# A change to a kernel

A Trainium2 kernel in Tile for eight cores. Each change is traced through the code before it is run; then its result is given, and at the end why.

## The inputs

From the reference program:

~~~python
kernel_name = 'mk_macaron_d2_jaxref_r8_f5cf4f'
~~~

The reference program's inputs, by name, type and shape, before any split over the cores:

~~~text
L0_attn_x: bfloat16 [16, 256, 128]
L0_attn_Wqa: bfloat16 [128, 64]
L0_attn_Wqb: bfloat16 [64, 128]
L0_attn_Wkva: bfloat16 [128, 32]
L0_attn_Wkvb: bfloat16 [32, 64]
L0_attn_Wout: bfloat16 [128, 128]
L0_attn_bout: bfloat16 [128]
L0_ffn_w_gate: bfloat16 [352, 128]
L0_ffn_w_up: bfloat16 [352, 128]
L0_ffn_w_down: bfloat16 [128, 352]
L1_attn_Wqkv: bfloat16 [128, 384]
L1_attn_bqkv: bfloat16 [384]
L1_attn_Wout: bfloat16 [128, 128]
L1_attn_bout: bfloat16 [128]
L1_ffn_router_w: bfloat16 [8, 128]
L1_ffn_w_gate: bfloat16 [8, 128, 512]
L1_ffn_w_up: bfloat16 [8, 128, 512]
L1_ffn_w_down: bfloat16 [8, 512, 128]
~~~

## The kernel

This version passes the check below.

~~~python
import numpy as np
from concourse import mybir
import concourse.bass as bass
F32 = mybir.dt.float32
F32R = mybir.dt.float32r
F16 = mybir.dt.float16
BF16 = mybir.dt.bfloat16
I16 = mybir.dt.int16
OP = mybir.AluOpType
ACT = mybir.ActivationFunctionType
AX = mybir.AxisListType
def input_shard_spec():
    r = ("core_a", "core_b", "hbm")
    return {"L0_attn_x": (r, None, None), "L0_ffn_w_gate": (r, None), "L0_ffn_w_up": (r, None)}
def _host_consts():
    d = 8
    inv_freq = (1.0 / 10000.0 ** (np.arange(0, d, 2, dtype=np.float32) / d)).astype(np.float32)
    t = np.arange(256, dtype=np.float32)
    fr = np.outer(t, inv_freq).astype(np.float32)
    cos, sin = np.cos(fr), np.sin(fr)
    tab = np.zeros((128, 2, 16), np.float32)
    for tt in range(2):
        c, s = cos[tt * 128:(tt + 1) * 128], sin[tt * 128:(tt + 1) * 128]
        tab[:, tt, 0:8:2] = c
        tab[:, tt, 1:8:2] = c
        tab[:, tt, 8:16:2] = -s
        tab[:, tt, 9:16:2] = s
    return tab.reshape(128, 32)
def kernel(tc, ins, outs):
    nc = tc.nc
    import ml_dtypes
    V, S, G, T = nc.vector, nc.scalar, nc.gpsimd, nc.tensor
    ident_d = nc.inline_tensor(np.eye(128, dtype=np.float32).astype(ml_dtypes.bfloat16), name="ident_c")
    identf_d = nc.inline_tensor(np.eye(128, dtype=np.float32), name="identf_c")
    identh_d = nc.inline_tensor(np.eye(128, dtype=np.float16), name="identh_c")
    rope_d = nc.inline_tensor(_host_consts(), name="rope_c")
    hm_d = nc.inline_tensor(np.repeat(np.eye(16, dtype=np.float32), 8, axis=0), name="hm_c")
    kk, qq = np.meshgrid(np.arange(128), np.arange(128), indexing="xy")
    NEG = -30000.0
    msk = np.zeros((128, 2, 128), np.float32)
    msk[:, 0, :] = np.where(kk > qq, NEG, 0.0)
    msk[:, 1, :] = np.where(kk < qq, NEG, 0.0)
    msk_d = nc.inline_tensor(msk.reshape(128, 256), name="mask_c")
    import contextlib
    st = contextlib.ExitStack()
    with st:
        cp = st.enter_context(tc.sbuf_pool(name="const", bufs=1))
        wk = st.enter_context(tc.sbuf_pool(name="work", bufs=1))
        ps = st.enter_context(tc.psum_pool(name="psum", bufs=2))
        def sb(shape, dt, name):
            return cp.tile(shape, dt, name=name)
        x_bf = sb([128, 4, 128], BF16, "x_bf")
        nc.sync.dma_start(out=x_bf[:], in_=ins["L0_attn_x"].rearrange("b (t p) e -> p (b t) e", p=128))
        wgu_n = sb([88, 128], BF16, "wgu_n")
        nc.scalar.dma_start(out=wgu_n[0:44], in_=ins["L0_ffn_w_gate"][:, :])
        nc.scalar.dma_start(out=wgu_n[44:88], in_=ins["L0_ffn_w_up"][:, :])
        identf = sb([128, 128], F32, "identf")
        nc.sync.dma_start(out=identf[:], in_=identf_d[:, :])
        wd_n = sb([128, 352], BF16, "wd_n")
        nc.sync.dma_start(out=wd_n[:], in_=ins["L0_ffn_w_down"][:, :])
        ident = sb([128, 128], BF16, "ident")
        nc.sync.dma_start(out=ident[:], in_=ident_d[:, :])
        identh = sb([128, 128], F16, "identh")
        nc.sync.dma_start(out=identh[:], in_=identh_d[:, :])
        rope = sb([128, 2, 16], F32, "rope")
        nc.sync.dma_start(out=rope[:], in_=rope_d[:, :].rearrange("p (t c) -> p t c", t=2))
        wqa = sb([128, 64], BF16, "wqa")
        nc.scalar.dma_start(out=wqa[:], in_=ins["L0_attn_Wqa"][:, :])
        wqb = sb([64, 128], BF16, "wqb")
        nc.scalar.dma_start(out=wqb[:], in_=ins["L0_attn_Wqb"][:, :])
        wkva = sb([128, 32], BF16, "wkva")
        nc.scalar.dma_start(out=wkva[:], in_=ins["L0_attn_Wkva"][:, :])
        wkvb = sb([32, 64], BF16, "wkvb")
        nc.scalar.dma_start(out=wkvb[:], in_=ins["L0_attn_Wkvb"][:, :])
        wo0 = sb([128, 128], BF16, "wo0")
        nc.sync.dma_start(out=wo0[:], in_=ins["L0_attn_Wout"][:, :])
        bo0 = sb([1, 128], BF16, "bo0")
        nc.sync.dma_start(out=bo0[:], in_=ins["L0_attn_bout"][None, :])
        wqkv1 = sb([128, 384], BF16, "wqkv1")
        nc.sync.dma_start(out=wqkv1[:], in_=ins["L1_attn_Wqkv"][:, :])
        bq1 = sb([1, 384], BF16, "bq1")
        nc.sync.dma_start(out=bq1[:], in_=ins["L1_attn_bqkv"][None, :])
        wo1 = sb([128, 128], BF16, "wo1")
        nc.sync.dma_start(out=wo1[:], in_=ins["L1_attn_Wout"][:, :])
        bo1 = sb([1, 128], BF16, "bo1")
        nc.sync.dma_start(out=bo1[:], in_=ins["L1_attn_bout"][None, :])
        rw = sb([8, 128], BF16, "rw")
        nc.sync.dma_start(out=rw[:], in_=ins["L1_ffn_router_w"][:, :])
        hmask = sb([128, 16], F32, "hmask")
        nc.sync.dma_start(out=hmask[:], in_=hm_d[:, :])
        maskt = sb([128, 2, 128], F32, "maskt")
        nc.sync.dma_start(out=maskt[:], in_=msk_d[:, :].rearrange("p (t c) -> p t c", t=2))
        mwg = sb([128, 8, 512], BF16, "mwg")
        mwu = sb([128, 8, 512], BF16, "mwu")
        mwd = sb([128, 8, 4, 128], BF16, "mwd")
        for h in range(2):
            es = slice(4 * h, 4 * h + 4)
            nc.sync.dma_start(out=mwg[:, es, :], in_=ins["L1_ffn_w_gate"][es].rearrange("e k f -> k e f"))
            nc.sync.dma_start(out=mwu[:, es, :], in_=ins["L1_ffn_w_up"][es].rearrange("e k f -> k e f"))
            nc.sync.dma_start(out=mwd[:, es], in_=ins["L1_ffn_w_down"][es].rearrange("e (c p) d -> p e c d", p=128))
        ones = sb([128, 512], BF16, "ones")
        V.memset(ones[:], 1.0)
        nhalf = sb([128, 4], F32, "nhalf")
        V.memset(nhalf[:], -0.5)
        zrow = sb([128, 512], BF16, "zrow")
        V.memset(zrow[:], 0.0)
        def bc(ap, n):
            return ap.unsqueeze(len(ap.shape)).to_broadcast(list(ap.shape) + [n])
        log = {}
        def note(key, ins):
            log.setdefault(key, []).append(ins)
        def after(x, y):
            tc.add_manual_dep(x.ins, y.ins.name, mybir.DependencyInfo(mybir.DependencyClass.NoSync, mybir.DependencyReason.DATA), reason="table order")
        def quant(src, dst, P, nb, tag, floor=1e-12, bufs=1, e1=V, e2=V):
            amax = wk.tile([128, nb], F32, name="q_amax", tag=tag + "a", bufs=bufs)[:P]
            note((tag, "first"), V.tensor_reduce(out=amax, in_=src, axis=AX.X, op=OP.max, apply_absolute_value=True))
            V.tensor_scalar(out=amax, in0=amax, scalar1=1.0 / 6.0, scalar2=floor, op0=OP.mult, op1=OP.max)
            inv = wk.tile([128, nb], F32, name="q_inv", tag=tag + "i", bufs=bufs)[:P]
            V.tensor_scalar(out=inv, in0=amax, scalar1=1.0 + 2.0 ** -16, scalar2=None, op0=OP.mult)
            V.reciprocal(out=inv, in_=inv)
            xn = wk.tile([128, nb, 16], F32, name="q_xn", tag={"wq2": "P1"}.get(tag, tag + "x"), bufs=bufs)[:P]
            e1.tensor_tensor(out=xn, in0=src, in1=bc(inv, 16), op=OP.mult)
            m = wk.tile([128, nb, 16], BF16, name="q_m", tag=tag + "m", bufs=1)[:P]
            V.tensor_scalar(out=m.bitcast(I16), in0=xn.bitcast(I16)[:, :, 1::2], scalar1=0x7F80, scalar2=None, op0=OP.bitwise_and)
            V.tensor_scalar(out=m, in0=m, scalar1=1.0, scalar2=96.0, op0=OP.max, op1=OP.mult)
            t = wk.tile([128, nb, 16], BF16, name="q_t", tag=tag + "t", bufs=1)[:P]
            V.tensor_tensor(out=t, in0=xn, in1=m, op=OP.add)
            V.tensor_tensor(out=t, in0=t, in1=m, op=OP.subtract)
            note((tag, "last"), e2.tensor_tensor(out=dst, in0=t, in1=bc(amax, 16), op=OP.mult))
        wgu_q = sb([88, 128], F32, "wgu_q")
        quant(wgu_n[:].rearrange("p (b k) -> p b k", k=16), wgu_q[:].rearrange("p (b k) -> p b k", k=16), 88, 8, "wq1")
        wmine = sb([128, 88], F32R, "wmine")
        pt = ps.tile([128, 88], F32, name="pt", tag="bigX", bufs=4)
        T.transpose(pt[:], wgu_q[:], identf[:88, :88])
        S.copy(out=wmine[:], in_=pt[:])
        wguT = sb([128, 8, 88], F32R, "wguT")
        wd_q = sb([128, 352], BF16, "wd_q")
        wdT = sb([128, 3, 128], BF16, "wdT")
        CH = [(0, 128), (128, 128), (256, 96)]
        w0 = sb([128, 192], F32R, "w0")
        wqaT = sb([64, 128], BF16, "wqaT")
        wkvaT = sb([32, 128], BF16, "wkvaT")
        bqc = sb([128, 2], F32, "bqc")
        bvb = sb([128, 128], BF16, "bvb")
        bout = sb([128, 2, 128], F32, "bout")
        rwT = sb([128, 8], BF16, "rwT")
        qpad = [sb([128, 2, 5, 4, 32], F16, f"qpad{b}") for b in range(2)]
        vaug0 = [sb([128, 2, 4, 9], F16, f"vaug0{b}") for b in range(2)]
        vaug1 = [sb([128, 2, 16, 9], F16, f"vaug1{b}") for b in range(2)]
        lall = sb([128, 4, 32], F32, "lall")
        def send_weights():
            with tc.collective(replica_groups=[list(range(8))], shared_outs=[wguT[:]], sems=1) as cc:
                (recv,) = cc.sems
                cc.remote_dma_broadcast_einops(wguT[:], wmine[:], remote_sem=recv, repeat="R p f -> S p R f")
                cc.wait_inc(recv, 16, acquire=[wguT[:]])
        def prep():
            quant(wd_n[:].rearrange("p (b k) -> p b k", k=16), wd_q[:].rearrange("p (b k) -> p b k", k=16), 128, 22, "wq2", e1=G, e2=G)
            for c, (o, n) in enumerate(CH):
                pt = ps.tile([128, 128], BF16, name="pt", tag="bigX", bufs=4)
                note("prep_pe", T.transpose(pt[:n, :], wd_q[:, o:o + n], ident[:]))
                S.copy(out=wdT[:n, c, :], in_=pt[:n, :])
            pt = ps.tile([128, 128], BF16, name="pt", tag="bigX", bufs=4)
            note("prep_pe", T.transpose(pt[:64, :], wqa[:], ident[:]))
            S.copy(out=wqaT[:], in_=pt[:64, :])
            pt = ps.tile([128, 128], BF16, name="pt", tag="bigX", bufs=4)
            note("prep_pe", T.transpose(pt[:32, :], wkva[:], ident[:]))
            S.copy(out=wkvaT[:], in_=pt[:32, :])
            pw = ps.tile([128, 512], F32, name="pw", tag="accX", bufs=1)
            note("prep_pe", T.matmul(pw[:, 0:128], wqaT[:], wqb[:], start=True, stop=True))
            S.copy(out=w0[:, 0:128], in_=pw[:, 0:128])
            pw = ps.tile([128, 512], F32, name="pw", tag="accX", bufs=1)
            note("prep_pe", T.matmul(pw[:, 0:64], wkvaT[:], wkvb[:], start=True, stop=True))
            S.copy(out=w0[:, 128:192].rearrange("p (c f) -> p f c", c=2), in_=pw[:, 0:64].rearrange("p (f c) -> p f c", c=2))
            pbq = ps.tile([128, 2], F32, name="pbq", tag="accY", bufs=1)
            for c in range(2):
                note("prep_pe", T.matmul(pbq[:, c:c + 1], bq1[:, c * 128:(c + 1) * 128], ones[0:1, 0:1], start=True, stop=True))
            S.copy(out=bqc[:], in_=pbq[:])
            pbv = ps.tile([128, 512], F32, name="pbv", tag="accY", bufs=1)
            note("prep_pe", T.matmul(pbv[:, 0:128], bq1[:, 256:384], ones[0:1, 0:128], start=True, stop=True))
            S.copy(out=bvb[:], in_=pbv[:, 0:128])
            pbo = ps.tile([128, 512], F32, name="pbo", tag="accY", bufs=1)
            note("prep_pe", T.matmul(pbo[:, 0:128], ones[0:1, 0:128], bo0[:], start=True, stop=True))
            S.copy(out=bout[:, 0, :], in_=pbo[:, 0:128])
            pbo = ps.tile([128, 512], F32, name="pbo", tag="accY", bufs=1)
            note("prep_pe", T.matmul(pbo[:, 0:128], ones[0:1, 0:128], bo1[:], start=True, stop=False))
            note("prep_pe", T.matmul(pbo[:, 0:128], bvb[:], wo1[:], start=False, stop=True))
            S.copy(out=bout[:, 1, :], in_=pbo[:, 0:128])
            pt = ps.tile([128, 128], BF16, name="pt", tag="bigX", bufs=4)
            note("prep_pe", T.transpose(pt[:, 0:8], rw[:], ident[:8, :8]))
            S.copy(out=rwT[:], in_=pt[:, 0:8])
            for b in range(2):
                G.memset(qpad[b][:], 0.0)
                G.memset(vaug0[b][:], 1.0)
                G.memset(vaug1[b][:], 1.0)
        def wt(shape, dt, name, b, bufs=1):
            return wk.tile(shape, dt, name=f"{name}{b}", tag=f"{name}{b}", bufs=bufs)
        cur = ["Y"]
        def big(shape, dt, name, lane=None):
            lane = lane or cur[0]
            return ps.tile(shape, dt, name=name, tag="big" + lane, bufs=4 if lane == "X" else 2)
        def acc(shape, dt, name, lane=None):
            return ps.tile(shape, dt, name=name, tag="acc" + (lane or cur[0]), bufs=1)
        def lnorm(xin, b, dt):
            stt = wt([128, 2, 6], F32, "ln_st", b)
            mv = wt([128, 2, 2], F32, "ln_mv", b)
            for i in range(2):
                note(("ln", b), V.bn_stats(out=stt[:, i, :], in_=xin[:, i, :]))
            for i in range(2):
                V.bn_aggr(out=mv[:, i, :], in_=stt[:, i, :])
            rs = wt([128, 2], F32, "ln_rs", b)
            V.tensor_scalar(out=rs[:], in0=mv[:, :, 1], scalar1=1e-5, scalar2=None, op0=OP.add)
            G.tensor_tensor(out=rs[:], in0=rs[:], in1=nhalf[:, 0:2], op=OP.pow)
            xn = wt([128, 2, 128], dt, "ln_xn" + ("f" if dt == F32 else "b"), b)
            for i in range(2):
                V.tensor_scalar(out=xn[:, i, :], in0=xin[:, i, :], scalar1=mv[:, i, 0:1], scalar2=rs[:, i:i + 1], op0=OP.subtract, op1=OP.mult)
            return xn
        def transp(src, b, f32):
            pt = big([128, 256], F32 if f32 else BF16, "ptx")
            for i in range(2):
                T.transpose(pt[:, i * 128:(i + 1) * 128], src[:, i, :], identf[:] if f32 else ident[:])
            o = wt([128, 256], F32R if f32 else BF16, "xT" + ("f" if f32 else "b"), b)
            S.copy(out=o[:], in_=pt[:])
            return o
        def ffn(b, xin, xout, lane1=None):
            xn = lnorm(xin, b, F32)
            yield
            xq = wt([128, 2, 128], F32, "xq", b)
            quant(xn[:].rearrange("p n (b k) -> p (n b) k", k=16), xq[:].rearrange("p n (b k) -> p (n b) k", k=16), 128, 16, f"qx{b}")
            yield
            xqT = transp(xq, b, True)
            h = wt([128, 2, 352], F32, "ffn_h", b)
            for i in range(2):
                g = big([128, 352], F32, "fg", i and lane1)
                T.matmul(g[:], xqT[:, i * 128:(i + 1) * 128], wguT[:, :, 0:44], start=True, stop=True)
                u = big([128, 352], F32, "fu", i and lane1)
                note(("fu", b), T.matmul(u[:], xqT[:, i * 128:(i + 1) * 128], wguT[:, :, 44:88], start=True, stop=True))
                th = wt([128, 352], F32, "ffn_t", b, 2)
                S.activation(out=th[:], in_=g[:], func=ACT.Tanh, scale=0.5)
                note(("fh", b), V.scalar_tensor_tensor(out=h[:, i, :], in0=th[:], scalar=1.0, in1=g[:], op0=OP.add, op1=OP.mult))
                V.tensor_tensor(out=h[:, i, :], in0=h[:, i, :], in1=u[:], op=OP.mult)
                yield
            hq = wt([128, 2, 352], BF16, "ffn_hq", b)
            hqT = wt([128, 2, 3, 128], BF16, "ffn_hqT", b)
            yb = acc([128, 2, 128], F32, "ffn_y")
            for i in range(2):
                quant(h[:, i].rearrange("p (b k) -> p b k", k=16), hq[:, i].rearrange("p (b k) -> p b k", k=16), 128, 22, f"qh{b}{i}", floor=2e-12, e1=G if b and i else V, e2=G if b and not i else V)
                pt = big([128, 512], BF16, "pth")
                for c, (o, n) in enumerate(CH):
                    T.transpose(pt[:n, c * 128:(c + 1) * 128], hq[:, i, o:o + n], ident[:])
                S.copy(out=hqT[:, i, 0:2, :], in_=pt[:, 0:256].rearrange("p (c t) -> p c t", c=2))
                S.copy(out=hqT[:96, i, 2, :], in_=pt[:96, 256:384])
                y = yb[:, i, :]
                for c, (o, n) in enumerate(CH):
                    T.matmul(y, hqT[:n, i, c, :], wdT[:n, c, :], start=(c == 0), stop=(c == 2))
                V.scalar_tensor_tensor(out=xout[:, i, :], in0=y, scalar=0.25, in1=xin[:, i, :], op0=OP.mult, op1=OP.add)
                yield
        def row_max(scores_for):
            mT = wk.tile([128, 4, 256], BF16, name="mT", tag="mT")
            for qb in range(2):
                mpad = wk.tile([128, 4, 4, 32], BF16, name="mpad", tag="mpad")
                V.memset(mpad[:], 0.0)
                mx = wk.tile([128, 4, 4], F32, name="mx", tag="mx")
                for i in range(4):
                    for j in range(4):
                        srow = wk.tile([128, 256], F32, name="srow", tag="srow", bufs=2)
                        nk = scores_for(qb, i, j, srow)
                        V.reduce_max(out=mx[:, i, j:j + 1], in_=srow[:, 0:nk], axis=AX.X)
                V.tensor_scalar(out=mpad[:, :, :, 0], in0=mx[:], scalar1=-1.0, scalar2=None, op0=OP.mult)
                pt = big([128, 512], BF16, "ptm")
                for i in range(4):
                    T.transpose(pt[:, i * 128:(i + 1) * 128], mpad[:, i].rearrange("p j d -> p (j d)"), ident[:])
                S.copy(out=mT[:, :, qb * 128:(qb + 1) * 128], in_=pt[:].rearrange("p (i q) -> p i q", i=4))
            return mT
        def out_proj(av, xb, xout, wo, b, slot):
            l = lall[:, slot, :]
            V.tensor_copy(out=l.rearrange("p (t h) -> p t h", t=2), in_=av[:, :, :, 8])
            r = wt([128, 32], F32, "rl", b)
            V.reciprocal(out=r[:], in_=l)
            O = wt([128, 2, 128], F16, "O", b)
            V.tensor_tensor(out=O[:].rearrange("p t (h d) -> p t h d", d=8), in0=av[:, :, :, 0:8], in1=bc(r[:].rearrange("p (t h) -> p t h", t=2), 8), op=OP.mult)
            pt = big([128, 256], F16, "pto", "Y")
            for t in range(2):
                T.transpose(pt[:, t * 128:(t + 1) * 128], O[:, t, :], identh[:])
            OT = wt([128, 256], F16, "OT", b)
            S.copy(out=OT[:], in_=pt[:])
            y = acc([128, 2, 128], F32, "yo", "Y")
            for t in range(2):
                T.matmul(y[:, t, :], OT[:, t * 128:(t + 1) * 128], wo[:], start=True, stop=True)
            V.tensor_tensor(out=xout, in0=y[:], in1=xb[:], op=OP.add)
        def attn0(b, xin, xout, safe):
            xn = lnorm(xin, b, F32)
            yield
            xnT = transp(xn, b, True)
            xb = wt([128, 2, 128], F32, "xb", b)
            G.tensor_tensor(out=xb[:], in0=xin, in1=bout[:, 0:1, :].to_broadcast([128, 2, 128]), op=OP.add)
            pq = acc([128, 2, 256], F32, "pq")
            for t in range(2):
                T.matmul(pq[:, t, 0:192], xnT[:, t * 128:(t + 1) * 128], w0[:], start=True, stop=True)
            yield
            r1 = wt([128, 2, 20, 8], F32, "rope1", b)
            r2 = wt([128, 2, 20, 8], F32, "rope2", b)
            qk = pq[:, :, 0:160].rearrange("p t (h d) -> p t h d", d=8)
            V.tensor_tensor(out=r1[:], in0=qk, in1=rope[:, :, 0:8].unsqueeze(2).to_broadcast([128, 2, 20, 8]), op=OP.mult)
            V.tensor_tensor(out=r2[:, :, :, 0:8:2], in0=qk[:, :, :, 1:8:2], in1=rope[:, :, 8:16:2].unsqueeze(2).to_broadcast([128, 2, 20, 4]), op=OP.mult)
            V.tensor_tensor(out=r2[:, :, :, 1:8:2], in0=qk[:, :, :, 0:8:2], in1=rope[:, :, 9:16:2].unsqueeze(2).to_broadcast([128, 2, 20, 4]), op=OP.mult)
            S.copy(out=vaug0[b][:, :, :, 0:8], in_=pq[:, :, 160:192].rearrange("p t (j d) -> p t j d", d=8))
            V.tensor_tensor(out=qpad[b][:, :, 4, :, 0:8], in0=r1[:, :, 16:20, :], in1=r2[:, :, 16:20, :], op=OP.add)
            QT = wt([128, 5, 256], F16, "QT0", b)
            for t in range(2):
                V.tensor_tensor(out=qpad[b][:, t, 0:4, :, 0:8].rearrange("p i j d -> p j i d"),
                                in0=r1[:, t, 0:16, :].rearrange("p (j i) d -> p j i d", j=4),
                                in1=r2[:, t, 0:16, :].rearrange("p (j i) d -> p j i d", j=4), op=OP.add)
                pt = big([128, 640], F16, "ptq")
                for i in range(5):
                    T.transpose(pt[:, i * 128:(i + 1) * 128], qpad[b][:, t, i].rearrange("p j d -> p (j d)"), identh[:])
                S.copy(out=QT[:, :, t * 128:(t + 1) * 128], in_=pt[:].rearrange("p (i q) -> p i q", i=5))
                yield
            yield "q"
            sc = 8 ** -0.5
            mT = None
            if safe:
                def scores_for(qb, i, j, srow):
                    pS = big([128, 512], F32, "pS")
                    nk = 128 * (qb + 1)
                    T.matmul(pS[:, 0:nk], QT[32 * j:32 * j + 8, i, qb * 128:(qb + 1) * 128], QT[32 * j:32 * j + 8, 4, 0:nk], start=True, stop=True)
                    if qb:
                        V.tensor_copy(out=srow[:, 0:128], in_=pS[:, 0:128])
                    V.tensor_tensor(out=srow[:, qb * 128:qb * 128 + 128], in0=pS[:, qb * 128:qb * 128 + 128], in1=maskt[:, 0, :], op=OP.add)
                    return nk
                mT = row_max(scores_for)
            Pall = wt([128, 4, 4, 4, 128], BF16, "P", b)
            blocks = ((0, 0, 0), (2, 1, 1), (1, 0, 1))
            for bi, kb, qb in blocks:
                P = Pall[:, bi]
                for j in range(4):
                    pS = big([128, 512], F32, "sc0", "Y")
                    note(("a0p", b, safe), T.matmul(pS[:], QT[32 * j:32 * j + 8, 4, kb * 128:(kb + 1) * 128], QT[32 * j:32 * j + 8, 0:4, qb * 128:(qb + 1) * 128], start=True, stop=not safe))
                    if safe:
                        T.matmul(pS[:], ones[32 * j:32 * j + 1, 0:128], mT[32 * j:32 * j + 1, :, qb * 128:(qb + 1) * 128], start=False, stop=True)
                    note(("a0", b, safe), S.activation(out=P[:, j].rearrange("p i q -> p (i q)"), in_=pS[:], func=ACT.Exp, scale=sc))
                    if kb == qb:
                        G.affine_select(out=P[:, j], in_=P[:, j], pattern=[[0, 4], [1, 128]], compare_op=OP.is_ge, fill=0.0, base=0, channel_multiplier=-1)
                    if j % 2:
                        yield
            av = acc([128, 2, 16, 16], F32, "av", "Y")
            for j in range(4):
                for i in range(4):
                    h = 4 * j + i
                    T.matmul(av[:, 0, h, 0:9], Pall[:, 0, j, i, :], vaug0[b][:, 0, j, :], start=True, stop=True)
                    T.matmul(av[:, 1, h, 0:9], Pall[:, 1, j, i, :], vaug0[b][:, 0, j, :], start=True, stop=False)
                    T.matmul(av[:, 1, h, 0:9], Pall[:, 2, j, i, :], vaug0[b][:, 1, j, :], start=False, stop=True)
                yield
            out_proj(av, xb, xout, wo0, b, b)
            yield
        def attn1(b, xin, xout, safe):
            xn = lnorm(xin, b, BF16)
            yield
            xnT = transp(xn, b, False)
            xb = wt([128, 2, 128], F32, "xb", b)
            G.tensor_tensor(out=xb[:], in0=xin, in1=bout[:, 1:2, :].to_broadcast([128, 2, 128]), op=OP.add)
            pq = big([128, 2, 256], F32, "pq1")
            for c in range(2):
                T.matmul(pq[:, c, :], wqkv1[:, c * 128:(c + 1) * 128], xnT[:], start=True, stop=True)
            KT = wt([128, 256], F16, "KT1", b)
            S.activation(out=KT[:], in_=pq[:, 1], func=ACT.Identity, bias=bqc[:, 1:2])
            q16 = wt([128, 256], F16, "q16", b)
            V.tensor_scalar(out=q16[:], in0=pq[:, 0], scalar1=bqc[:, 0:1], scalar2=None, op0=OP.add)
            Qm = wk.tile([128, 16, 256], F16, name=f"Qm{b}", tag="Qm")
            for h in range(8):
                V.tensor_scalar(out=Qm[:, h], in0=q16[:], scalar1=hmask[:, h:h + 1], scalar2=None, op0=OP.mult)
            for h in (8, 12):
                o = Qm[:, h:h + 4, :]
                G.affine_select(out=o, in_=q16[:].unsqueeze(1).to_broadcast([128, 4, 256]), pattern=[[-8, 4], [0, 256]], compare_op=OP.is_ge, fill=0.0, base=-8 * h, channel_multiplier=1)
                G.affine_select(out=o, in_=o, pattern=[[8, 4], [0, 256]], compare_op=OP.is_ge, fill=0.0, base=8 * h + 7, channel_multiplier=-1)
            pv = acc([128, 2, 128], F32, "pv1")
            for t in range(2):
                T.matmul(pv[:, t, :], xnT[:, t * 128:(t + 1) * 128], wqkv1[:, 256:384], start=True, stop=True)
            V.tensor_copy(out=vaug1[b][:, :, :, 0:8], in_=pv[:].rearrange("p t (h d) -> p t h d", d=8))
            yield
            sc = float(np.float32(1.0 / np.sqrt(128)))
            if safe:
                def scores_for(qb, h, srow):
                    pS = big([128, 512], F32, "pS")
                    T.matmul(pS[:, 0:256], Qm[:, h, qb * 128:(qb + 1) * 128], KT[:], start=True, stop=True)
                    V.tensor_copy(out=srow[:, qb * 128:qb * 128 + 128], in_=pS[:, qb * 128:qb * 128 + 128])
                    o = 128 * (1 - qb)
                    V.tensor_tensor(out=srow[:, o:o + 128], in0=pS[:, o:o + 128], in1=maskt[:, qb, :], op=OP.add)
                    return 256
                mT = wk.tile([128, 256], BF16, name="mT16", tag="mT")
                for qb in range(2):
                    mx = wk.tile([128, 16], F32, name="mx", tag="mx")
                    for h in range(16):
                        srow = wk.tile([128, 256], F32, name="srow", tag="srow", bufs=2)
                        scores_for(qb, h, srow)
                        V.reduce_max(out=mx[:, h:h + 1], in_=srow[:], axis=AX.X)
                    mb = wk.tile([128, 16], BF16, name="mb", tag="mpad")
                    V.tensor_scalar(out=mb[:], in0=mx[:], scalar1=-1.0, scalar2=None, op0=OP.mult)
                    pt = big([128, 128], BF16, "ptm")
                    T.transpose(pt[:16, :], mb[:], ident[:])
                    S.copy(out=mT[:16, qb * 128:(qb + 1) * 128], in_=pt[:16, :])
            Pall = wt([128, 2, 16, 256], BF16, "P", b)
            av = None
            for h0 in range(0, 20, 4):
                if h0 < 16:
                    for kb in range(2):
                        for h in (h0, h0 + 2):
                            pS = big([128, 2, 256], F32, "sc1")
                            note(("a1p", b, safe), T.matmul(pS[:], KT[:, kb * 128:(kb + 1) * 128], Qm[:, h:h + 2, :], start=True, stop=not safe))
                            if safe:
                                md = wk.tile([128, 2, 256], BF16, name="md", tag="md", bufs=2)
                                for dh in range(2):
                                    V.tensor_scalar(out=md[:16, dh], in0=mT[:16], scalar1=identf[:16, h + dh:h + dh + 1], scalar2=None, op0=OP.mult)
                                T.matmul(pS[:], ones[0:16, 0:128], md[:16], start=False, stop=True)
                            note(("a1", b, safe), S.activation(out=Pall[:, kb, h:h + 2, :], in_=pS[:], func=ACT.Exp, scale=sc))
                            yield
                        ob = 1 - kb
                        pp = Pall[:, kb, h0:h0 + 4, ob * 128:(ob + 1) * 128]
                        sgn = 1 if kb == 0 else -1
                        G.affine_select(out=pp, in_=pp, pattern=[[0, 4], [-sgn, 128]], compare_op=OP.is_ge, fill=0.0, base=0, channel_multiplier=sgn)
                if h0 >= 4:
                    if av is None:
                        av = acc([128, 2, 16, 16], F32, "av")
                    for h in range(h0 - 4, h0):
                        for qb in range(2):
                            for kb in range(2):
                                T.matmul(av[:, qb, h, 0:9], Pall[:, kb, h, qb * 128:(qb + 1) * 128], vaug1[b][:, kb, h, :], start=(kb == 0), stop=(kb == 1))
            yield "s"
            out_proj(av, xb, xout, wo1, b, 2 + b)
            yield
        def warm(y, w, n):
            w = w[:, 0:min(128, w.shape[-1])]
            for _ in range(n):
                T.matmul(y[0:w.shape[-1]], w, zrow[:], start=True, stop=False, skip_group_check=True)
        def moe(b, xin, xout, key, ntanh, nwarm):
            xn = lnorm(xin, b, BF16)
            yield
            xnT = transp(xn, b, False)
            lg = big([128, 2, 8], F32, "lg")
            for i in range(2):
                T.matmul(lg[:, i, :], xnT[:, i * 128:(i + 1) * 128], rwT[:], start=True, stop=True)
            l = lg
            top = wt([128, 2, 8], F32, "top", b)
            for i in range(2):
                V.max(out=top[:, i, :], in_=l[:, i, :])
            sm = wt([128, 2], F32, "sm", b)
            V.tensor_tensor(out=sm[:], in0=top[:, :, 0], in1=top[:, :, 1], op=OP.add)
            d = wt([128, 2, 8], F32, "d", b)
            V.scalar_tensor_tensor(out=d[:], in0=l[:], scalar=2.0, in1=bc(sm[:], 8), op0=OP.mult, op1=OP.subtract)
            th = wt([128, 2, 8], F32, "th", b)
            S.activation(out=th[:], in_=d[:], func=ACT.Tanh, scale=0.5)
            mk = wt([128, 2, 8], F32, "mk", b)
            V.tensor_tensor(out=mk[:], in0=l[:], in1=top[:, :, 1:2].to_broadcast([128, 2, 8]), op=OP.is_ge)
            cw = wt([128, 2, 8], F32, "cw", b)
            note(("cw", key, b), V.scalar_tensor_tensor(out=cw[:], in0=th[:], scalar=1.0, in1=mk[:], op0=OP.add, op1=OP.mult))
            yield "h"
            xs = wt([128, 8, 256], BF16, "xs", b)
            yb = acc([128, 512], F32, "moe_y", "X")
            y = yb[:, 0:256]
            sls = {}
            def weight(e):
                dg = wt([128, 2, 2, 128], BF16, "dg", b, 2)
                pxs = big([128, 2, 256], F32, "pxs", "X")
                for k in ((0,), (1,)) if e == 0 else ((0, 1),):
                    n = len(k)
                    G.affine_select(out=dg[:, k[0]:k[0] + n].rearrange("p k i j -> p i k j"), in_=cw[:, :, e + k[0]:e + k[0] + n].unsqueeze(3).to_broadcast([128, 2, n, 128]), pattern=[[0, 2], [0, n], [1, 128]], compare_op=OP.is_equal, fill=0.0, base=0, channel_multiplier=-1)
                for k in range(2):
                    for i in range(2):
                        T.matmul(pxs[:, k, i * 128:(i + 1) * 128], xn[:, i, :], dg[:, k, i], start=True, stop=True)
                S.copy(out=xs[:, e:e + 2, :], in_=pxs[:])
            def gate(k):
                e, c2 = k // 2, k % 2
                g = big([128, 2, 256], F32, "gm", "X")
                for c in range(2):
                    cc = (c2 * 2 + c) * 128
                    note((key, b, "p"), T.matmul(g[:, c, :], mwg[:, e, cc:cc + 128], xnT[:], start=True, stop=True))
                if k >= ntanh:
                    sl = wt([128, 2, 256], BF16, "sl", b, 3)
                    note((key, b), S.activation(out=sl[:], in_=g[:], func=ACT.Silu))
                else:
                    t1 = wk.tile([128, 2, 256], F32, name="slt", tag="slt", bufs=2)
                    S.activation(out=t1[:], in_=g[:], func=ACT.Tanh, scale=0.5)
                    sl = wt([128, 2, 256], BF16, "sl", b, 3)
                    V.scalar_tensor_tensor(out=sl[:], in0=t1[:], scalar=1.0, in1=g[:], op0=OP.add, op1=OP.mult)
                sls[k] = sl
            gate(0)
            gate(1)
            weight(0)
            warm(yb, xnT, nwarm)
            for k in range(16):
                e, c2 = k // 2, k % 2
                u = big([128, 2, 256], F32, "um", "X")
                for c in range(2):
                    cc = (c2 * 2 + c) * 128
                    note((key, b, "p"), T.matmul(u[:, c, :], mwu[:, e, cc:cc + 128], xs[:, e, :], start=True, stop=True))
                h = wt([128, 2, 256], BF16, "hm", b, 3)
                sl = sls.pop(k)
                if k >= ntanh:
                    V.tensor_tensor(out=h[:], in0=sl[:], in1=u[:], op=OP.mult)
                else:
                    V.scalar_tensor_tensor(out=h[:], in0=sl[:], scalar=0.5, in1=u[:], op0=OP.mult, op1=OP.mult)
                if k + 2 < 16:
                    gate(k + 2)
                if k % 4 == 2 and k < 14:
                    weight(e + 1)
                for c in range(2):
                    for i in range(2):
                        T.matmul(y[:, i * 128:(i + 1) * 128], h[:, c, i * 128:(i + 1) * 128], mwd[:, e, c2 * 2 + c, :], start=False, stop=(k == 15 and c == 1), skip_group_check=True)
                yield
            V.scalar_tensor_tensor(out=xout, in0=y[:].rearrange("p (n d) -> p n d", n=2), scalar=0.25, in1=xin, op0=OP.mult, op1=OP.add)
            yield
        def mix(*parts):
            live = list(parts)
            while live:
                nxt = []
                for g, n, stop in live:
                    ok = True
                    for _ in range(n):
                        try:
                            y = next(g)
                        except StopIteration:
                            ok = False
                            break
                        if y is not None and y == stop:
                            ok = False
                            break
                    if ok:
                        nxt.append((g, n, stop))
                live = nxt
        xr = [sb([128, 4, 128], F32, f"xr{i}") for i in range(5)]
        finA = sb([128, 258], BF16, "finA")
        finB = sb([128, 256], BF16, "finB")
        fins = [t[:, 0:256].rearrange("p (n d) -> p n d", n=2) for t in (finA, finB)]
        every = [sb([128, 8, 258], BF16, "everyA"), sb([128, 8, 256], BF16, "everyB")]
        ov = outs[0].rearrange("(r b) (t p) e -> p r b t e", r=8, p=128)
        def sl_(t, b):
            return t[:, 2 * b:2 * b + 2, :]
        def seq(*gs):
            for g in gs:
                yield from g
        def on(lane, g):
            while True:
                cur[0] = lane
                try:
                    y = next(g)
                except StopIteration:
                    return
                yield y
        def preload(func, prev):
            jt = wk.tile([128, 1], F32, name="junk", tag="junk", bufs=1)
            log.setdefault("junk", []).append((S.activation(out=jt[:], in_=nhalf[:, 0:1], func=func), prev))
        def head(m):
            for y in m:
                yield y
                if y == "h":
                    return
        def trunk(safe):
            F1 = [on("YX"[b], ffn(b, sl_(x_bf, b), sl_(xr[0], b), "X")) for b in range(2)]
            A0 = [on("YX"[b], attn0(b, sl_(xr[0], b), sl_(xr[1], b), safe)) for b in range(2)]
            F2 = [on("XY"[b], ffn(b, sl_(xr[1], b), sl_(xr[2], b))) for b in range(2)]
            M1 = [on("XY"[b], moe(b, sl_(xr[2], b), sl_(xr[3], b), ("m1", safe), 0 if safe or b == 0 else 8, (6, 1)[b])) for b in range(2)]
            A1 = [on("YY"[b], attn1(b, sl_(xr[3], b), sl_(xr[4], b), safe)) for b in range(2)]
            M2 = [on("YY"[b], moe(b, sl_(xr[4], b), fins[b], ("m2", safe), 0 if safe or b == 1 else 8, (1, 1)[b])) for b in range(2)]
            if safe:
                for b in range(2):
                    g = seq(F1[b], A0[b], F2[b], M1[b], A1[b], M2[b])
                    mix((g, 1, None))
                for b in range(2):
                    exchange(b)
                return
            next(F1[0])
            next(F1[0])
            send_weights()
            next(F1[0])
            next(F1[0])
            prep()
            next(F1[1])
            mix((F1[0], 1, None))
            mix((A0[0], 2, None), (F1[1], 1, None))
            mix((A0[1], 1, "q"))
            mix((F2[0], 1, None), (A0[1], 1, None))
            preload(ACT.Silu, ("a0", 1, False))
            mix((M1[0], 2, None), (seq(F2[1], head(M1[1])), 1, None))
            preload(ACT.Exp, (("m1", False), 0))
            mix((seq(A1[0], head(M2[0])), 2, None), (M1[1], 1, None))
            preload(ACT.Exp, (("m1", False), 1))
            mix((seq(A1[1], head(M2[1])), 2, None), (M2[0], 1, None))
            flag()
            exchange(0)
            mix((M2[1], 1, None))
            exchange(1)
            after(log["fh", 1][0], log["qh01", "last"][0])
            after(log["wq2", "first"][0], log["qx0", "last"][0])
            after(log["ln", 1][0], log["qx0", "last"][0])
            after(log["qx1", "first"][0], log["fh", 0][1])
            for x in log["prep_pe"]:
                after(x, log["fu", 0][1])
            for junk, prev in log["junk"]:
                after(junk, log[prev][-1])
            m1, m2 = ("m1", False), ("m2", False)
            after(log[m1, 0][0], log["a0", 1, False][-1])
            after(log[m1, 1][0], log["a1", 0, False][-1])
            after(log["a1", 1, False][0], log[m1, 1][-1])
            after(log[m2, 0][0], log["a1", 1, False][-1])
            after(log[m2, 1][0], log["a1", 1, False][-1])
            after(log[m1, 0, "p"][0], log["a0p", 1, False][-1])
        def exchange(b):
            src = (finA, finB)[b]
            n = src.shape[-1]
            ev = every[b]
            with tc.collective(replica_groups=[list(range(8))], shared_outs=[ev[:]], sems=1) as cc:
                (recv,) = cc.sems
                cc.remote_dma_broadcast_einops(ev[:], src[:], remote_sem=recv, repeat="R p f -> S p R f")
                cc.wait_inc(recv, 16, acquire=[ev[:]])
            for q in range(4):
                eng = nc.sync if q % 2 else nc.scalar
                if b == 0:
                    eng = nc.sync
                for r in range(2 * q, 2 * q + 2):
                    eng.dma_start(out=ov[:, r, b], in_=ev[:, r, 0:256].rearrange("p (t e) -> p t e", t=2))
        def flag():
            okt = sb([128, 128], F32, "okt")
            okl = sb([128, 1], F32, "okl")
            lf = lall[:].rearrange("p s c -> p (s c)")
            okf = V.tensor_scalar(out=okt[:], in0=lf, scalar1=1e-25, scalar2=None, op0=OP.is_ge)
            V.scalar_tensor_tensor(out=okt[:], in0=lf, scalar=1e25, in1=okt[:], op0=OP.is_le, op1=OP.mult)
            V.tensor_reduce(out=okl[:], in_=okt[:], axis=AX.X, op=OP.min)
            V.tensor_copy(out=finA[:, 256:258], in_=okl[:].to_broadcast([128, 2]))
            after(okf, log["cw", ("m2", False), 1][0])
        def all_ok():
            okl = sb([128, 1], F32, "okall")
            V.tensor_reduce(out=okl[:], in_=every[0][:, :, 256], axis=AX.X, op=OP.min)
            pk = big([128, 512], F32, "pk")
            onesf = sb([128, 1], F32, "onesf")
            V.memset(onesf[:], 1.0)
            T.matmul(pk[0:1, 0:1], okl[:], onesf[:], start=True, stop=True)
            nok = sb([1, 1], mybir.dt.int32, "nok")
            V.tensor_copy(out=nok[:], in_=pk[0:1, 0:1])
            return nc.values_load(nok[0:1, 0:1], min_val=0, max_val=128)
        trunk(False)
        with tc.If(all_ok() < 128):
            trunk(True)
~~~

## The check

Each version is built for the chip and then run in the instruction-level simulator with its race detector on. The run must end, and the outputs must be finite and agree with the reference within bounds. A version can fail by a data race, a semaphore race, a deadlock, NaN or inf, wrong values, a read of memory that it has not written, or a refusal by the build. The simulator fills memory that was never written with NaN and refuses most reads of bytes that still belong to an earlier tile. Tile gives a tile its slot at its first write; tiles of one tag take their slots in the order in which the code first writes them, while other ready work may be reordered; a deadlock over slots is found when the kernel is built. The race detector takes semaphore waits and drains, with what follows from them, as order. Queue order serves between TensorE's matmuls and transposes, except in the row-tile case below; on another engine it does not order a compute instruction's write after an earlier compute instruction's read, whatever the distance. It also counts as data races, when nothing orders them, two engines on one PSUM bank and 32-partition quadrant, reads included; two matmuls from different row tiles of one tiling mode into one bank and quadrant; and two Pool instructions in which different Q7 cores both read or both write the same 16 partitions, the cores being counted from each operand's start partition. A wait on an engine's compute instruction covers its earlier compute instructions. Most reads of SBUF or PSUM bytes last written under another tensor's name are refused, padding included.

## Change 1, to the kernel above

~~~diff
--- before.py
+++ after.py
@@ -438,75 +438,76 @@
             lg = big([128, 2, 8], F32, "lg")
             for i in range(2):
                 T.matmul(lg[:, i, :], xnT[:, i * 128:(i + 1) * 128], rwT[:], start=True, stop=True)
-            l = lg
-            top = wt([128, 2, 8], F32, "top", b)
-            for i in range(2):
-                V.max(out=top[:, i, :], in_=l[:, i, :])
-            sm = wt([128, 2], F32, "sm", b)
-            V.tensor_tensor(out=sm[:], in0=top[:, :, 0], in1=top[:, :, 1], op=OP.add)
-            d = wt([128, 2, 8], F32, "d", b)
-            V.scalar_tensor_tensor(out=d[:], in0=l[:], scalar=2.0, in1=bc(sm[:], 8), op0=OP.mult, op1=OP.subtract)
-            th = wt([128, 2, 8], F32, "th", b)
-            S.activation(out=th[:], in_=d[:], func=ACT.Tanh, scale=0.5)
-            mk = wt([128, 2, 8], F32, "mk", b)
-            V.tensor_tensor(out=mk[:], in0=l[:], in1=top[:, :, 1:2].to_broadcast([128, 2, 8]), op=OP.is_ge)
             cw = wt([128, 2, 8], F32, "cw", b)
-            note(("cw", key, b), V.scalar_tensor_tensor(out=cw[:], in0=th[:], scalar=1.0, in1=mk[:], op0=OP.add, op1=OP.mult))
+            cwq = wt([128, 2], F32, "cwq", b)
+            xa = wt([128, 2, 128], F32, "xb", b)
+            def router():
+                l = lg
+                top = wt([128, 2, 8], F32, "top", b)
+                for i in range(2):
+                    V.max(out=top[:, i, :], in_=l[:, i, :])
+                sm = wt([128, 2], F32, "sm", b)
+                V.tensor_tensor(out=sm[:], in0=top[:, :, 0], in1=top[:, :, 1], op=OP.add)
+                d = wt([128, 2, 8], F32, "d", b)
+                V.scalar_tensor_tensor(out=d[:], in0=l[:], scalar=2.0, in1=bc(sm[:], 8), op0=OP.mult, op1=OP.subtract)
+                th = wt([128, 2, 8], F32, "th", b)
+                S.activation(out=th[:], in_=d[:], func=ACT.Tanh, scale=0.5)
+                mk = wt([128, 2, 8], F32, "mk", b)
+                V.tensor_tensor(out=mk[:], in0=l[:], in1=top[:, :, 1:2].to_broadcast([128, 2, 8]), op=OP.is_ge)
+                note(("cw", key, b), V.scalar_tensor_tensor(out=cw[:], in0=th[:], scalar=1.0, in1=mk[:], op0=OP.add, op1=OP.mult))
+                G.tensor_scalar(out=cwq[:], in0=cw[:, :, 0], scalar1=0.25, scalar2=None, op0=OP.mult)
             yield "h"
             xs = wt([128, 8, 256], BF16, "xs", b)
             yb = acc([128, 512], F32, "moe_y", "X")
-            y = yb[:, 0:256]
-            sls = {}
-            def weight(e):
+            y = yb
+            warm(yb, xnT, nwarm)
+            def weight(e, n):
                 dg = wt([128, 2, 2, 128], BF16, "dg", b, 2)
+                G.affine_select(out=dg[:, 0:n].rearrange("p k i j -> p i k j"), in_=cw[:, :, e:e + n].unsqueeze(3).to_broadcast([128, 2, n, 128]), pattern=[[0, 2], [0, n], [1, 128]], compare_op=OP.is_equal, fill=0.0, base=0, channel_multiplier=-1)
                 pxs = big([128, 2, 256], F32, "pxs", "X")
-                for k in ((0,), (1,)) if e == 0 else ((0, 1),):
-                    n = len(k)
-                    G.affine_select(out=dg[:, k[0]:k[0] + n].rearrange("p k i j -> p i k j"), in_=cw[:, :, e + k[0]:e + k[0] + n].unsqueeze(3).to_broadcast([128, 2, n, 128]), pattern=[[0, 2], [0, n], [1, 128]], compare_op=OP.is_equal, fill=0.0, base=0, channel_multiplier=-1)
-                for k in range(2):
+                for k in range(n):
                     for i in range(2):
                         T.matmul(pxs[:, k, i * 128:(i + 1) * 128], xn[:, i, :], dg[:, k, i], start=True, stop=True)
-                S.copy(out=xs[:, e:e + 2, :], in_=pxs[:])
-            def gate(k):
-                e, c2 = k // 2, k % 2
-                g = big([128, 2, 256], F32, "gm", "X")
-                for c in range(2):
-                    cc = (c2 * 2 + c) * 128
-                    note((key, b, "p"), T.matmul(g[:, c, :], mwg[:, e, cc:cc + 128], xnT[:], start=True, stop=True))
-                if k >= ntanh:
-                    sl = wt([128, 2, 256], BF16, "sl", b, 3)
-                    note((key, b), S.activation(out=sl[:], in_=g[:], func=ACT.Silu))
-                else:
-                    t1 = wk.tile([128, 2, 256], F32, name="slt", tag="slt", bufs=2)
-                    S.activation(out=t1[:], in_=g[:], func=ACT.Tanh, scale=0.5)
-                    sl = wt([128, 2, 256], BF16, "sl", b, 3)
-                    V.scalar_tensor_tensor(out=sl[:], in0=t1[:], scalar=1.0, in1=g[:], op0=OP.add, op1=OP.mult)
-                sls[k] = sl
-            gate(0)
-            gate(1)
-            weight(0)
-            warm(yb, xnT, nwarm)
-            for k in range(16):
-                e, c2 = k // 2, k % 2
-                u = big([128, 2, 256], F32, "um", "X")
-                for c in range(2):
-                    cc = (c2 * 2 + c) * 128
-                    note((key, b, "p"), T.matmul(u[:, c, :], mwu[:, e, cc:cc + 128], xs[:, e, :], start=True, stop=True))
-                h = wt([128, 2, 256], BF16, "hm", b, 3)
-                sl = sls.pop(k)
-                if k >= ntanh:
-                    V.tensor_tensor(out=h[:], in0=sl[:], in1=u[:], op=OP.mult)
-                else:
-                    V.scalar_tensor_tensor(out=h[:], in0=sl[:], scalar=0.5, in1=u[:], op0=OP.mult, op1=OP.mult)
-                if k + 2 < 16:
-                    gate(k + 2)
-                if k % 4 == 2 and k < 14:
-                    weight(e + 1)
-                for c in range(2):
+                S.copy(out=xs[:, e:e + n, :], in_=pxs[:, 0:n])
+            for e in range(8):
+                o = 0 if e else 256
+                for c2 in range(2):
+                    g = big([128, 2, 256], F32, "gm", "X")
+                    for c in range(2):
+                        cc = (c2 * 2 + c) * 128
+                        note((key, b, "p"), T.matmul(g[:, c, :], mwg[:, e, cc:cc + 128], xnT[:], start=True, stop=True))
+                    u = big([128, 2, 256], F32, "um", "X")
+                    for c in range(2):
+                        cc = (c2 * 2 + c) * 128
+                        note((key, b, "p"), T.matmul(u[:, c, :], mwu[:, e, cc:cc + 128], xs[:, e, :] if e else xnT[:], start=True, stop=True))
+                    h = wt([128, 2, 256], BF16, "hm", b, 3)
+                    silu = 2 * e + c2 >= ntanh
+                    if silu:
+                        sl = wt([128, 2, 256], BF16, "sl", b, 3)
+                        note((key, b), S.activation(out=sl[:], in_=g[:], func=ACT.Silu))
+                    else:
+                        t1 = wk.tile([128, 2, 256], F32, name="slt", tag="slt", bufs=2)
+                        S.activation(out=t1[:], in_=g[:], func=ACT.Tanh, scale=0.5)
+                        sl = wk.tile([128, 2, 256], F32, name="sl2", tag="sl2", bufs=2)
+                        V.scalar_tensor_tensor(out=sl[:], in0=t1[:], scalar=1.0, in1=g[:], op0=OP.add, op1=OP.mult)
+                    if silu:
+                        V.tensor_tensor(out=h[:], in0=sl[:], in1=u[:], op=OP.mult)
+                    else:
+                        V.scalar_tensor_tensor(out=h[:], in0=sl[:], scalar=0.5, in1=u[:], op0=OP.mult, op1=OP.mult)
+                    if e == 0 and c2 == 0:
+                        router()
+                    elif c2 == 0 and e % 2 == 0:
+                        weight(e + 1, 2 if e < 6 else 1)
+                    if e == 0 and c2 == 1:
+                        weight(1, 2)
+                    for c in range(2):
+                        for i in range(2):
+                            T.matmul(y[:, i * 128 + o:(i + 1) * 128 + o], h[:, c, i * 128:(i + 1) * 128], mwd[:, e, c2 * 2 + c, :], start=False, stop=(e in (0, 7) and c2 == 1 and c == 1), skip_group_check=True)
+                    yield
+                if e == 0:
                     for i in range(2):
-                        T.matmul(y[:, i * 128:(i + 1) * 128], h[:, c, i * 128:(i + 1) * 128], mwd[:, e, c2 * 2 + c, :], start=False, stop=(k == 15 and c == 1), skip_group_check=True)
-                yield
-            V.scalar_tensor_tensor(out=xout, in0=y[:].rearrange("p (n d) -> p n d", n=2), scalar=0.25, in1=xin, op0=OP.mult, op1=OP.add)
+                        V.scalar_tensor_tensor(out=xa[:, i], in0=y[:, 256 + i * 128:384 + i * 128], scalar=cwq[:, i:i + 1], in1=xin[:, i], op0=OP.mult, op1=OP.add)
+            V.scalar_tensor_tensor(out=xout, in0=y[:, 0:256].rearrange("p (n d) -> p n d", n=2), scalar=0.25, in1=xa[:], op0=OP.mult, op1=OP.add)
             yield
         def mix(*parts):
             live = list(parts)
@@ -584,6 +585,7 @@
             mix((seq(A1[0], head(M2[0])), 2, None), (M1[1], 1, None))
             preload(ACT.Exp, (("m1", False), 1))
             mix((seq(A1[1], head(M2[1])), 2, None), (M2[0], 1, None))
+            next(M2[1])
             flag()
             exchange(0)
             mix((M2[1], 1, None))
~~~

### Trace

1. Hunks in order.
 - Router block: `top, sm, d, th, mk` and the write of `cw` move into `router()`. New tiles: `cwq` (tag `cwq{b}`, 8 bytes per partition) and `xa` (existing tag `xb{b}`, 1 buffer).
 - After `yield "h"`: `warm` moves ahead of the gates, and `y` becomes the whole `yb` (512 columns, accX).
 - `weight(e, n)`: one `affine_select`, `n` experts, `pxs` in bigX, `xs[:, e:e+n]`.
 - Expert loop: gate and up are issued together. Expert 0 uses `xnT` as moving operand and columns 256 to 511 of `y`. A new F32 tag `sl2` has 2 buffers. `stop` is set at e=0 and e=7.
 - `xa` is formed after expert 0, and the last instruction adds `xa` in place of `xin`.
 - `trunk`: `next(M2[1])` before `flag()`.

2. Generator flow. `head(M2[1])` returns after "h", leaving `M2[1]` suspended at `yield "h"`; the list still holds it, so it is not closed. `flag()` reads `log["cw", ("m2", False), 1][0]`, and that note now lies in `router()`, after "h". Would the key be missing? `next(M2[1])` runs warm, gate, up, h, then `router()` at e=0, c2=0, then yields. The key exists before `flag()`, and `okf` is traced after the `cw` instruction, so the manual edge points backwards in trace order. Closed.

3. Late router and PSUM slots. `lg` now lives across "h". For M1[1], M2[0] and M2[1] it takes one of two bigY slots. Does A1 starve?
 - In the mix of A1[1] with M2[0], A1[1] makes two steps first: `lnorm`, then `ptx`, `pq1` and `pv1`. `lg` holds one slot, `ptx` the other, and `pq1` follows either release.
 - M2[0] then emits `router()`. Its reads (`V.max`, `d`, `mk`) depend only on `lg` and its own small tiles, not on A1[1], so `lg` is freed whatever A1 does.
 - M1[1] beside A1[0] has the same form.
 - M1[0] is in lane X: `lg`, `gm`, `um` and the next `gm` fill four slots, and the next `um` needs one back. The first Silu frees `gm` and the `h` after it frees `um`; that Silu waits by `after(log[m1, 0][0], log["a0", 1, False][-1])` for an Exp of A0[1]. All A0[1] X tiles come earlier in code, and its `sc0` and `av` are Y tiles. No ring.

4. Table-order edges. M1[1] and M2[0] have `ntanh` 8, so their first logged Silu is at 2*e+c2 = 8 and waits for the last Exp of A1[0] or A1[1]. Meanwhile the MoE holds bigX and accX tiles while A1 uses bigY and accY, so the waiting Silu holds nothing the Exp needs. M2[1] has `ntanh` 0; its first Silu waits for A1[1], wholly traced before. Closed.

5. Weights by hand. e=0, c2=0: `router()`. e=0, c2=1: `weight(1, 2)` writes `xs` 1 and 2. e=2, c2=0: `weight(3, 2)`. e=4: `weight(5, 2)`. e=6: `weight(7, 1)`. Odd e writes nothing. Up reads `xs[:, e, :]` for e=1 to 7, each already emitted; `xs[:, 0]` is never written, but `xs[:, e, :] if e else xnT[:]` never reads it. With n=1 only `dg[:, 0]` and `pxs[:, 0:1]` are written and read. Every `cw` read in `weight` follows `router()`.

6. Accumulator. `warm` runs 6 or 1 matmuls (`nwarm` is never 0) with `start=True` over 512 columns of `zrow`, so the whole bank is zero with its bits set, as the Trainium skill's PSUM page describes for a matmul with `first_mm`. Expert 0 adds into 256 to 511 (o=256), experts 1 to 7 into 0 to 255 (o=0), all `start=False`. No later `start=True` lands in this bank, since `pxs`, `gm` and `um` are other tiles. The e=0 `stop` changes no bits.

7. Bank conflict: VectorE reads `y[:, 256 + i * 128:384 + i * 128]` while TensorE may be ready to add e=1 into columns 0 to 255 of the same bank. Columns differ but the bank does not, and the PSUM page says same bank and quadrant collides even on disjoint columns. Both accesses are to the one tile `yb`, and Tile serializes two engines on one bank within a tensor. The read waits for expert 0's matmuls and expert 1's wait for the read. Closed.

8. Arithmetic. Before: `xs` = cw*xn, h = silu*up, out = 0.25*sum + xin. Scaling the up input by a per-token cw equals scaling the output row by cw, because the down projection is linear per token. Output partitions are tokens of block i, and `cwq[:, i:i+1]` is 0.25*cw for expert 0 of that block. So `xa[:, i]` = 0.25*cw*y0 + xin, and the end adds 0.25 of experts 1 to 7. The tanh branch keeps (t+1)*g*0.5*u, now with `sl` in F32. Values agree to rounding.

9. `xa` in tag `xb{b}`. Order per b: A0's xb, M1's xa, A1's xb, M2's xa. A0's xb is last read in `out_proj`, before M1[b] is traced; M1[b] ends before A1[b] starts in both trunks; A1[b] ends before M2[b] starts. Both halves of `xa` are written before `in1=xa[:]`. Slots rotate without a ring.

10. Operand legality. `G.tensor_scalar` reads and writes SBUF only, starting at partition 0, so cores and partitions match; the VectorE read of `cwq` is a cross-engine dependency that Tile tracks. The `xa` instruction has one PSUM tensor, one SBUF tensor and a `[128, 1]` SBUF scalar, with F32 output. Legal by the VectorE and PSUM pages.

11. SBUF space, bytes per partition, padded to 32.
 - const: loads, masks and fills 34272; weights, `qpad`, `vaug`, `lall` 14880; five `xr` 10240; `finA`, `finB` 1056; `every` 8224; flag and `all_ok` tiles 640. Sum 69312.
 - work: quant tags 1088 + 1600 + 4352 + 12032 = 19072 (`wq2` shares `P1`); `wt` tags 50144 per b, 100288; `mT` 2048, `mpad` 1024, `mx` 64, `srow` 2048, `Qm` 8192, `md` 2048, `slt` 4096, `junk` 32, together 19552. Sum 138912.
 - Before: 208224. Added: `sl2` 2 × 2048 = 4096 and `cwq` 2 × 32 = 64. After: 212384.
 - The SBUF page gives 224 − 16, about 208 KiB. It fits with about 400 bytes left, a margin that a small hidden reserve could eat.

12. Exchange order. `exchange(0)` needs `okl`, hence `cw` of M2[1], traced before it; the first step of M2[1] needs only bigX slots and accX after M2[0]. `finA` columns 0 to 255 come from M2[0], 256 and 257 from `flag()`. No wait depends on later instructions.

13. Weighing. No fault was found. The riskiest access is the mid-stream VectorE read of `yb` columns 256 to 511, closed by same-tile bank ordering. The longer life of `lg` is closed by a router depending on nothing later, and the missing key by `next(M2[1])`. The remaining doubt is the small SBUF margin, which would show as a build refusal. The forecast is a pass.

Verdict before the run: it passes the check (chance of passing: 83 in 100).

### Result

The version passed the check.

## Why change 1 passed

A near version read memory that it had not written, or went out of bounds:

~~~text
concourse.bass_interp.WorkerFailure: Worker process crashed during simulation: 1 (exit code 1), 2 (exit code 1), 3 (exit code 1), 4 (exit code 1), 5 (exit code 1), 6 (exit code 1), 7 (exit code 1), 8 (exit code 1)
Worker 1 raised RuntimeError: Attempt to read data for sbuf tensor xs0_921 (id: 185) accessed memory that's uninitialized
(The other workers' errors are in this exception's `raised`, and on stderr.)
~~~

From that version to this one (the hunks that bear on the fault; one other is left out):

~~~diff
--- before.py
+++ after.py
@@ -454,67 +456,57 @@
                 V.tensor_tensor(out=mk[:], in0=l[:], in1=top[:, :, 1:2].to_broadcast([128, 2, 8]), op=OP.is_ge)
                 note(("cw", key, b), V.scalar_tensor_tensor(out=cw[:], in0=th[:], scalar=1.0, in1=mk[:], op0=OP.add, op1=OP.mult))
+                G.tensor_scalar(out=cwq[:], in0=cw[:, :, 0], scalar1=0.25, scalar2=None, op0=OP.mult)
             yield "h"
             xs = wt([128, 8, 256], BF16, "xs", b)
             yb = acc([128, 512], F32, "moe_y", "X")
-            y = yb[:, 0:256]
-            sls = {}
-            def weight(*es):
+            y = yb
+            warm(yb, xnT, nwarm)
+            def weight(e, n):
                 dg = wt([128, 2, 2, 128], BF16, "dg", b, 2)
+                G.affine_select(out=dg[:, 0:n].rearrange("p k i j -> p i k j"), in_=cw[:, :, e:e + n].unsqueeze(3).to_broadcast([128, 2, n, 128]), pattern=[[0, 2], [0, n], [1, 128]], compare_op=OP.is_equal, fill=0.0, base=0, channel_multiplier=-1)
                 pxs = big([128, 2, 256], F32, "pxs", "X")
-                G.affine_select(out=dg[:].rearrange("p k i j -> p i k j"), in_=cw[:, :, es[0]:es[1] + 1:es[1] - es[0]].unsqueeze(3).to_broadcast([128, 2, 2, 128]), pattern=[[0, 2], [0, 2], [1, 128]], compare_op=OP.is_equal, fill=0.0, base=0, channel_multiplier=-1)
-                for k in range(2):
+                for k in range(n):
                     for i in range(2):
                         T.matmul(pxs[:, k, i * 128:(i + 1) * 128], xn[:, i, :], dg[:, k, i], start=True, stop=True)
-                S.copy(out=xs[:, es[0]:es[1] + 1:es[1] - es[0], :], in_=pxs[:])
-            def gate(k):
-                e, c2 = k // 2, k % 2
-                g = big([128, 2, 256], F32, "gm", "X")
-                for c in range(2):
-                    cc = (c2 * 2 + c) * 128
-                    note((key, b, "p"), T.matmul(g[:, c, :], mwg[:, e, cc:cc + 128], xnT[:], start=True, stop=True))
-                if k >= ntanh:
-                    sl = wt([128, 2, 256], BF16, "sl", b, 3)
-                    note((key, b), S.activation(out=sl[:], in_=g[:], func=ACT.Silu))
-                else:
-                    t1 = wk.tile([128, 2, 256], F32, name="slt", tag="slt", bufs=2)
-                    S.activation(out=t1[:], in_=g[:], func=ACT.Tanh, scale=0.5)
-                    sl = wt([128, 2, 256], BF16, "sl", b, 3)
-                    V.scalar_tensor_tensor(out=sl[:], in0=t1[:], scalar=1.0, in1=g[:], op0=OP.add, op1=OP.mult)
-                sls[k] = sl
-            gate(0)
-            gate(1)
-            warm(yb, xnT, nwarm)
-            xa = wt([128, 2, 128], F32, "xa", b)
-            cwq = wt([128, 2, 8], F32, "cwq", b)
-            for k in range(16):
-                e, c2 = k // 2, k % 2
-                u = big([128, 2, 256], F32, "um", "X")
-                for c in range(2):
-                    cc = (c2 * 2 + c) * 128
-                    note((key, b, "p"), T.matmul(u[:, c, :], mwu[:, e, cc:cc + 128], xs[:, e, :] if e % 2 else xnT[:], start=True, stop=True))
-                h = wt([128, 2, 256], BF16, "hm", b, 3)
-                sl = sls.pop(k)
-                if k >= ntanh:
-                    V.tensor_tensor(out=h[:], in0=sl[:], in1=u[:], op=OP.mult)
-                else:
-                    V.scalar_tensor_tensor(out=h[:], in0=sl[:], scalar=0.5, in1=u[:], op0=OP.mult, op1=OP.mult)
-                if k + 2 < 16:
-                    gate(k + 2)
-                if k == 0:
-                    router()
-                    G.tensor_scalar(out=cwq[:], in0=cw[:], scalar1=0.25, scalar2=None, op0=OP.mult)
-                if k in (0, 6):
-                    weight(e + 1, e + 3)
-                for c in range(2):
+                S.copy(out=xs[:, e:e + n, :], in_=pxs[:, 0:n])
+            for e in range(8):
+                o = 0 if e else 256
+                for c2 in range(2):
+                    g = big([128, 2, 256], F32, "gm", "X")
+                    for c in range(2):
+                        cc = (c2 * 2 + c) * 128
+                        note((key, b, "p"), T.matmul(g[:, c, :], mwg[:, e, cc:cc + 128], xnT[:], start=True, stop=True))
+                    u = big([128, 2, 256], F32, "um", "X")
+                    for c in range(2):
+                        cc = (c2 * 2 + c) * 128
+                        note((key, b, "p"), T.matmul(u[:, c, :], mwu[:, e, cc:cc + 128], xs[:, e, :] if e else xnT[:], start=True, stop=True))
+                    h = wt([128, 2, 256], BF16, "hm", b, 3)
+                    silu = 2 * e + c2 >= ntanh
+                    if silu:
+                        sl = wt([128, 2, 256], BF16, "sl", b, 3)
+                        note((key, b), S.activation(out=sl[:], in_=g[:], func=ACT.Silu))
+                    else:
+                        t1 = wk.tile([128, 2, 256], F32, name="slt", tag="slt", bufs=2)
+                        S.activation(out=t1[:], in_=g[:], func=ACT.Tanh, scale=0.5)
+                        sl = wk.tile([128, 2, 256], F32, name="sl2", tag="sl2", bufs=2)
+                        V.scalar_tensor_tensor(out=sl[:], in0=t1[:], scalar=1.0, in1=g[:], op0=OP.add, op1=OP.mult)
+                    if silu:
+                        V.tensor_tensor(out=h[:], in0=sl[:], in1=u[:], op=OP.mult)
+                    else:
+                        V.scalar_tensor_tensor(out=h[:], in0=sl[:], scalar=0.5, in1=u[:], op0=OP.mult, op1=OP.mult)
+                    if e == 0 and c2 == 0:
+                        router()
+                    elif c2 == 0 and e % 2 == 0:
+                        weight(e + 1, 2 if e < 6 else 1)
+                    if e == 0 and c2 == 1:
+                        weight(1, 2)
+                    for c in range(2):
+                        for i in range(2):
+                            T.matmul(y[:, i * 128 + o:(i + 1) * 128 + o], h[:, c, i * 128:(i + 1) * 128], mwd[:, e, c2 * 2 + c, :], start=False, stop=(e in (0, 7) and c2 == 1 and c == 1), skip_group_check=True)
+                    yield
+                if e == 0:
                     for i in range(2):
-                        if e % 2:
-                            T.matmul(y[:, i * 128:(i + 1) * 128], h[:, c, i * 128:(i + 1) * 128], mwd[:, e, c2 * 2 + c, :], start=False, stop=(k == 15 and c == 1), skip_group_check=True)
-                        else:
-                            T.matmul(yb[:, 256 + i * 128:384 + i * 128], h[:, c, i * 128:(i + 1) * 128], mwd[:, e, c2 * 2 + c, :], start=(k % 2 == 0 and c == 0 and e > 0), stop=(k % 2 == 1 and c == 1), skip_group_check=True)
-                if k % 4 == 1:
-                    for i in range(2):
-                        V.scalar_tensor_tensor(out=xa[:, i], in0=yb[:, 256 + i * 128:384 + i * 128], scalar=cwq[:, i, e:e + 1], in1=xin[:, i] if e == 0 else xa[:, i], op0=OP.mult, op1=OP.add)
-                yield
-            V.scalar_tensor_tensor(out=xout, in0=y[:].rearrange("p (n d) -> p n d", n=2), scalar=0.25, in1=xa[:], op0=OP.mult, op1=OP.add)
+                        V.scalar_tensor_tensor(out=xa[:, i], in0=y[:, 256 + i * 128:384 + i * 128], scalar=cwq[:, i:i + 1], in1=xin[:, i], op0=OP.mult, op1=OP.add)
+            V.scalar_tensor_tensor(out=xout, in0=y[:, 0:256].rearrange("p (n d) -> p n d", n=2), scalar=0.25, in1=xa[:], op0=OP.mult, op1=OP.add)
             yield
         def mix(*parts):
~~~

The place most easily broken is the fill of `xs`. Each slice read must be written first. The up matmul reads `xs[:, e, :] if e else xnT[:]`, so experts 1 to 7 need a slice. `weight(1, 2)` writes 1 and 2 during expert 0, and `weight(e + 1, 2 if e < 6 else 1)` at e = 2, 4 and 6 writes 3 and 4, 5 and 6, then 7. Every slice is written before its expert, and slice 0 is never read.

The near version read `xs` for odd experts only. `if k in (0, 6):` with `weight(e + 1, e + 3)` gave (1, 3) at k=0, but at k=6 e is 3, so it gave (4, 6). Slices 5 and 7 were never written. The simulator stopped at "sbuf tensor xs0_921", "uninitialized". The slice is not named; it is likely 5, read first at k=10. The deciding rule, that memory must be written before it is read, comes from the check and the message.

The near version also put `start=True` on the even experts after expert 0, in the bank that holds `y`. By the PSUM page that clears the bits of `y`'s columns, so its next matmul overwrites: likely wrong values, but the run stopped before its outputs could be compared. The passing version avoids it: expert 0 adds with `start=False` into 256 to 511 after `warm`, and no later matmul of that MoE restarts the bank.

On a chip. No chip run of this version is shown, and a pass in the simulator leaves that open.

The trace in hindsight. Steps 5 and 6 decided it: the `weight` calls counted by hand, and the accumulator with no later `start=True`. The SBUF sum in step 11 recounts to 212384 bytes against about 212,800, so about 400 are left. The result settles its doubt about a hidden reserve as far as the build goes. It also settles for the checker the `lg` slots of step 3 and the shared-bank read of step 7.

To carry over. When a change fills a buffer's slices by index arithmetic in a loop counter, list the slices each call writes and the slices each trip reads, and check that every read slice is written earlier.
